# A change to a kernel

A Trainium2 kernel in raw Bass. Each change is traced through the code before it is run; then its result is given, and at the end why.

## The inputs

The reference program's inputs, by name, type and shape:

~~~text
x: float32 [4, 1024, 512]
cond_1024: float32 [4, 512]
L1_cond_Wx: float32 [512, 2048]
L1_cond_Wh: float32 [512, 2048]
L1_cond_b: float32 [2048]
L2_cond_W_f: float32 [512, 512]
L2_cond_b_f: float32 [512]
L2_cond_W_i: float32 [512, 512]
L2_cond_b_i: float32 [512]
L2_cond_W_h: float32 [512, 512]
L2_cond_b_h: float32 [512]
L3_cond_Wx: float32 [512, 2048]
L3_cond_Wh: float32 [512, 2048]
L3_cond_b: float32 [2048]
~~~

## The kernel

This version passes the check below.

~~~python
import concourse.bass as bass
from concourse import mybir
from contextlib import ExitStack
F32 = mybir.dt.float32
F16 = mybir.dt.float16
BF16 = mybir.dt.bfloat16
I32 = mybir.dt.int32
ALU = mybir.AluOpType
ACT = mybir.ActivationFunctionType
AX = mybir.AxisListType
B, T, D = 4, 1024, 512
P = 128
NC = D // P
Q = 32
NJ = P // Q
G4 = 4 * D
NG = 4 * NC
TB = T // P
U = 8
UB = U * B
ROUNDS = T // U
XCOLS = T * B
V = 4
VB = V * B
BETWEEN = 3
SUMS = NC * B
PREP = 6
XTAIL = 2 * UB
NF = NC // 2
RUNS = ((0, 3, 1), (0, 0, 3), (NF, 3, 1), (NF, 0, 3))
GA = NG // 2
USUAL = (2.0 ** -6, 1.0)
H_SCALE = 2.0 ** 7
W_TOP = 2.0 ** 13
BIG = 3.0e38
class Sems:
    def __init__(self, nc, ctx, prefix, names):
        self.h = {n: ctx.enter_context(nc.semaphore(prefix + n)) for n in names.split()}
    def __getitem__(self, n):
        return self.h[n]
def in_chip_order():
    at = 0
    for chunk, gate, n in RUNS:
        yield at, slice(gate, gate + n), slice(chunk, chunk + NF)
        at += n * NF
def load_weight(dst, src, sp, sem, chunks=range(NC)):
    v = src.rearrange("(k p) (g m) -> p k g m", p=P, g=4)
    for k in chunks:
        for at, gates, units in in_chip_order():
            n = (gates.stop - gates.start) * NF
            sp.dma_start(dst[:, k, at * P:(at + n) * P].rearrange("p (g m) -> p g m", m=NF * P),
                         v[:, k, gates, units.start * P:units.stop * P]).then_inc(sem, 16)
def load_and_sparsify(nc, m, x, cond, lstm_loads):
    with ExitStack() as ctx:
        s = Sems(nc, ctx, "a_", "x0 x1 cond weights id0 tp cpv cps one absd recs recl expd thd zs cum le "
                                "hot gat gate2 msk upd recp")
        tp = [ctx.enter_context(nc.psum_tensor(f"tp{i}", [P, 512], F32)) for i in range(8)]
        PART = 4
        ring = m.scratch[:, 0:2 * PART * D].rearrange("p (n d) -> p n d", d=D)
        w = [m.scratch[:, 2 * PART * D + i * T:2 * PART * D + (i + 1) * T] for i in range(8)]
        ax, pi, dd = w[0:4], w[4:6], w[6:8]
        gm = ctx.enter_context(nc.sbuf_tensor("gm", [P, 2, T], F32))
        mk = ctx.enter_context(nc.sbuf_tensor("mk", [P, 2, T + 1], F32))
        sm = m.small
        n_tiles = B * NC
        block = ctx.enter_context(nc.Block())
        def col(k, n):
            return sm[:, k * n_tiles + n:k * n_tiles + n + 1]
        def xt(n):
            b, c = divmod(n, NC)
            return m.xa[:, c, 0:XCOLS].rearrange("p (t b) -> p b t", b=B)[:, b, :]
        @block.sync
        def _(sp):
            for k in range(B * TB // PART):
                if k >= 2:
                    sp.wait_ge(s["tp"], PART * (k - 1))
                b, half = divmod(k, TB // PART)
                sp.dma_start(ring[:, (k % 2) * PART:(k % 2 + 1) * PART, :],
                             x[b, half * PART * P:(half + 1) * PART * P, :].rearrange("(n p) d -> p n d", p=P)).then_inc(s[f"x{k % 2}"], 16)
                if k == 1:
                    with nc.allow_non_contiguous_dma(reason="small vectors, features to partitions"):
                        for c in range(NC):
                            sp.dma_start(m.cond[:, c, :], cond[:, c * P:(c + 1) * P].rearrange("b p -> p b")).then_inc(s["cond"], 16)
            for dst, src in lstm_loads:
                load_weight(dst, src, sp, s["weights"])
            sp.wait_ge(s["weights"], 16 * len(RUNS) * NC * len(lstm_loads))
        @block.gpsimd
        def _(pool):
            nc.gpsimd.memset(m.ident[:], 0.0).then_inc(s["id0"], 1)
            pool.wait_ge(s["id0"], 1)
            nc.gpsimd.affine_select(out=m.ident[:], in_=m.ident[:], compare_op=ALU.not_equal, fill=1.0,
                                    base=0, pattern=[[-1, P]], channel_multiplier=1).then_inc(s["id0"], 1)
            nc.gpsimd.memset(m.eps[:], 1e-8)
            nc.gpsimd.memset(m.xa_all[:, NC * XCOLS:], 0.0).then_inc(s["one"], 1)
            for i in range(2, n_tiles + 3):
                if i - 2 < n_tiles:
                    n = i - 2
                    pool.wait_ge(s["le"], n + 1)
                    if n >= 2:
                        pool.wait_ge(s["gat"], n - 1)
                    nc.gpsimd.tensor_tensor(dd[n % 2], mk[:, n % 2, 0:T], mk[:, n % 2, 1:T + 1], ALU.subtract).then_inc(s["hot"], 1)
                if i >= 3:
                    n = i - 3
                    pool.wait_ge(s["msk"], n + 1)
                    nc.gpsimd.tensor_tensor(xt(n), xt(n), gm[:, n % 2, :], ALU.mult).then_inc(s["upd"], 1)
        @block.tensor
        def _(pe):
            pe.wait_ge(s["id0"], 2)
            for n in range(B * TB):
                if n % PART == 0:
                    k = n // PART
                    pe.wait_ge(s[f"x{k % 2}"], 16 * (k // 2 + 1))
                if n >= 8:
                    pe.wait_ge(s["cpv"] if n % 2 == 0 else s["cps"], (n - 8) // 2 + 1)
                for c in range(NC):
                    last = nc.tensor.transpose(tp[n % 8][:, c * P:(c + 1) * P], ring[:, n % (2 * PART), c * P:(c + 1) * P], m.ident[:])
                last.then_inc(s["tp"], 1)
        def out_of(n):
            b, tb = divmod(n, TB)
            dst = m.xa[:, :, 0:XCOLS].rearrange("p c (t b) -> p c b t", b=B)[:, :, b, tb * P:(tb + 1) * P]
            return dst, tp[n % 8][:].rearrange("p (c t) -> p c t", c=NC)
        @block.scalar
        def _(act):
            def absolute(n):
                if n % NC == 0:
                    act.wait_ge(s["cpv"], (n // NC + 1) * TB // 2)
                    act.wait_ge(s["cps"], (n // NC + 1) * TB // 2)
                if n >= 4:
                    act.wait_ge(s["msk"], n - 3)
                nc.scalar.activation(ax[n % 4], xt(n), ACT.Abs, accum_out=col(0, n)).then_inc(s["absd"], 1)
            def exponential(n):
                act.wait_ge(s["recs"], n + 1)
                if n >= 2:
                    act.wait_ge(s["le"], n - 1)
                nc.scalar.activation(pi[n % 2], ax[n % 4], ACT.Exp, scale=col(2, n), accum_out=col(3, n)).then_inc(s["expd"], 1)
            def thresholds(n):
                act.wait_ge(s["recp"], n + 1)
                nc.scalar.activation(pi[n % 2], pi[n % 2], ACT.Copy, scale=col(4, n)).then_inc(s["thd"], 1)
            for i in range(n_tiles + 2):
                b, c = divmod(i, NC)
                if c == 0 and b < B:
                    for n in range(b * TB + 1, (b + 1) * TB, 2):
                        act.wait_ge(s["tp"], n + 1)
                        dst, src = out_of(n)
                        nc.scalar.activation(dst, src, ACT.Copy).then_inc(s["cps"], 1)
                if i >= 2:
                    thresholds(i - 2)
                if i < n_tiles:
                    absolute(i)
                if 1 <= i <= n_tiles:
                    exponential(i - 1)
        @block.vector
        def _(dve):
            nc.vector.memset(m.one[:], 1.0).then_inc(s["zs"], 1)
            nc.vector.memset(mk[:, :, 0:1], 1.0).then_inc(s["zs"], 1)
            dve.wait_ge(s["zs"], 2)
            running = m.one[:].broadcast_to([P, T])
            def reciprocal(n):
                dve.wait_ge(s["absd"], n + 1)
                nc.vector.reciprocal(col(1, n), col(0, n)).then_inc(s["recl"], 1)
                dve.wait_ge(s["recl"], n + 1)
                nc.vector.tensor_scalar(col(2, n), col(1, n), 2.0, None, ALU.mult).then_inc(s["recs"], 1)
            def reciprocal_pi(n):
                dve.wait_ge(s["expd"], n + 1)
                nc.vector.reciprocal(col(4, n), col(3, n)).then_inc(s["recp"], 1)
            def cumulate(n):
                b, c = divmod(n, NC)
                dve.wait_ge(s["thd"], n + 1)
                nc.vector.tensor_tensor_scan(pi[n % 2], running, pi[n % 2], 0.0, ALU.mult, ALU.add).then_inc(s["cum"], 1)
                dve.wait_ge(s["cum"], n + 1)
                if n >= 2:
                    dve.wait_ge(s["hot"], n - 1)
                nc.vector.tensor_scalar(mk[:, n % 2, 1:T + 1], pi[n % 2], 0.001, m.cond[:, c, b:b + 1], ALU.add, ALU.is_le).then_inc(s["le"], 1)
            def mask(n):
                dve.wait_ge(s["hot"], n + 1)
                nc.vector.tensor_tensor_reduce(out=dd[n % 2], in0=dd[n % 2], in1=ax[n % 4], scale=1.0, scalar=0.0, op0=ALU.mult,
                                               op1=ALU.add, accum_out=col(5, n)).then_inc(s["gat"], 1)
                dve.wait_ge(s["gat"], n + 1)
                nc.vector.scalar_tensor_tensor(col(6, n), mk[:, n % 2, T:T + 1], BIG, col(5, n), ALU.mult, ALU.add).then_inc(s["gate2"], 1)
                dve.wait_ge(s["gate2"], n + 1)
                if n >= 2:
                    dve.wait_ge(s["upd"], n - 1)
                nc.vector.tensor_scalar(gm[:, n % 2, :], ax[n % 4], col(6, n), 1.0, ALU.is_ge, ALU.add).then_inc(s["msk"], 1)
            dve.wait_ge(s["cond"], 16 * NC)
            for i in range(n_tiles + 3):
                b, c = divmod(i, NC)
                if c == 0 and b < B:
                    for n in range(b * TB, (b + 1) * TB, 2):
                        dve.wait_ge(s["tp"], n + 1)
                        dst, src = out_of(n)
                        nc.vector.tensor_copy(dst, src).then_inc(s["cpv"], 1)
                if i < n_tiles:
                    reciprocal(i)
                if 2 <= i < n_tiles + 2:
                    cumulate(i - 2)
                if 1 <= i <= n_tiles:
                    reciprocal_pi(i - 1)
                if i >= 3:
                    mask(i - 3)
def lstm(nc, m, tag, x_all, weights, wh, b, wh_there, also_load=()):
    with ExitStack() as ctx:
        s = Sems(nc, ctx, tag, "bias biasd biasp exponent usual sxb xh xscaled xhi xw sq vmax root prep zero br0 ones amaxk amax amaxall cond dbl hi lo next "
                               "gates_a tr_a to_a pre_a preo_a g_a pr_a c_a tc_a hi_a h_a "
                               "gates_b tr_b to_b pre_b preo_b g_b pr_b c_b tc_b hi_b h_b xadd "
                               + " ".join(f"wh{k}" for k in range(wh_there, NC)))
        sbt = lambda n, shape, dt=F32: ctx.enter_context(nc.sbuf_tensor(tag + n, shape, dt))
        pst = lambda n: ctx.enter_context(nc.psum_tensor(tag + n, [P, 512], F32))
        M = NF * B
        H = sbt("H", [P, V, NC, Q], F16)
        HH = sbt("HH", [P, 2, V, NC * B])
        XC = sbt("XC", [P, NC, VB])
        SXB = sbt("SXB", [P, NC, VB])
        XH = sbt("XH", [P, 2, NC, Q], F16)
        ONES = sbt("ONES", [P, Q], BF16)
        BR = sbt("BR", [P, NJ, NG * Q], BF16)
        BF = sbt("BF", [NJ, NG * Q])
        BP = sbt("BP", [NJ, 3, NG * Q], BF16)
        GT = sbt("GT", [P, NG, Q])
        CS = sbt("CS", [P, NC, B])
        one_sig = sbt("one_sig", [P, 1])
        low, one_less, em = sbt("low", [P, 1]), sbt("one_less", [P, 1]), sbt("em", [P, 1])
        amaxk = sbt("amaxk", [P, 2 * NC])
        sums = sbt("sums", [P, SUMS])
        amax, amaxall = sbt("amax", [P, 2]), sbt("amaxall", [P, 2])
        usual_i = sbt("usual_i", [P, 1], I32)
        root, e2, rcp, rcpm, sc, sch, sx, common, inv, half_inv = (
            sbt(n, [P, 1]) for n in ("root", "e2", "rcp", "rcpm", "sc", "sch", "sx", "common", "inv", "half_inv"))
        class Half:
            def __init__(self, name, chunk):
                at = 0 if chunk == 0 else GA
                self.ks = range(chunk, chunk + NF)
                self.chunks = slice(chunk, chunk + NF)
                self.cols = slice(chunk * B, (chunk + NF) * B)
                self.banks = [pst(f"P{name}{i}") for i in range(2)]
                self.at, self.gif, self.o = at, (at, at + 3 * NF), (at + 3 * NF, at + 4 * NF)
                pre, state = pst("PRE" + name), sbt("GB" + name, [P, 6 * M])
                self.pre_gif, self.pre_o = pre[:, 0:3 * M], pre[:, 3 * M:4 * M]
                blocks = state[:].rearrange("p (n m) -> p n m", m=M)
                self.tanhs = state[:].rearrange("p (n two m) -> p n two m", two=2, m=M)[:, :, 0, :]
                self.i_f, self.g_c, self.c = self.tanhs[:, 1:3, :], blocks[:, 0:2, :], blocks[:, 1, :]
                self.products = sbt("PR" + name, [P, 2, M])[:]
                self.tanh_c = pst("TC" + name)[:, 0:M]
                self.sig_o = sbt("SIGO" + name, [P, M])
        first, second = Half("A", 0), Half("B", NF)
        wx_sb, stage, w16, wx16, junk = weights
        xt = x_all[:, 0:NC * XCOLS].rearrange("p (c n) -> p c n", c=NC)
        xt_ahead = x_all[:, 2 * VB:2 * VB + NC * XCOLS].rearrange("p (c n) -> p c n", c=NC)
        block = ctx.enter_context(nc.Block())
        tile_cols = lambda w, k, j, lo, hi: w[:, k, :].rearrange("p (gc j i) -> p gc j i", j=NJ, i=Q)[:, lo:hi, j, :]
        by_unit = lambda a: a.rearrange("p (c b) -> p c b", b=B)
        g_cols = lambda w, k: w[:, k, :].rearrange("p (h n) -> p h n", h=2)[:, :, 0:NF * P]
        parts = lambda a: a.rearrange("p c (u s b) -> p c u s b", s=2, b=B)
        def wh_arrived(eng, chunks=range(NC)):
            for k in chunks:
                if k >= wh_there:
                    eng.wait_ge(s[f"wh{k}"], 16 * len(RUNS))
        @block.sync
        def _(sp):
            for k in range(wh_there, NC):
                load_weight(stage, wh, sp, s[f"wh{k}"], [k])
            with nc.allow_non_contiguous_dma(reason="the bias in the order of the column tiles"):
                v = b.rearrange("(g c j i) -> j g c i", g=4, j=NJ, i=Q)
                for at, gates, units in in_chip_order():
                    for g in range(gates.start, gates.stop):
                        here = (at + (g - gates.start) * NF) * Q
                        sp.dma_start(BF[:, here:here + NF * Q].rearrange("p (c i) -> p c i", c=NF),
                                     v[:, g, units, :]).then_inc(s["bias"], 16)
            sp.wait_ge(s["br0"], 1)
            for part in range(3):
                sp.wait_ge(s["biasd"], 3 + 2 * part - (part == 2))
                for j in range(NJ):
                    sp.dma_start(BR[part:part + 1, j, :], BP[j:j + 1, part, :]).then_inc(s["biasp"], 16)
            for dst, src in also_load:
                sp.dma_start(dst, src).then_inc(s["next"], 16)
            sp.wait_ge(s["biasp"], 16 * 3 * NJ)
            if also_load:
                sp.wait_ge(s["next"], 16 * len(also_load))
        @block.gpsimd
        def _(pool):
            def parts_of_x(x, buf, n):
                by_step = lambda a: a.rearrange("p c (u b) -> p c u b", b=B)
                hi, lo = parts(XH[:, buf])[:, :, :, 0, :], parts(XH[:, buf])[:, :, :, 1, :]
                nc.gpsimd.tensor_tensor(XC[:], x, SXB[:], ALU.mult).then_inc(s["xscaled"], 1)
                nc.gpsimd.tensor_tensor(hi, by_step(x), by_step(SXB[:]), ALU.mult).then_inc(s["xhi"], 1)
                pool.wait_ge(s["xscaled"], n)
                pool.wait_ge(s["xhi"], n)
                nc.gpsimd.tensor_tensor(lo, by_step(XC[:]), hi, ALU.subtract).then_inc(s["xh"], 1)
            nc.gpsimd.memset(BR[:], 0.0).then_inc(s["br0"], 1)
            nc.gpsimd.memset(ONES[:], 0.0).then_inc(s["ones"], 1)
            nc.gpsimd.memset(HH[:], 0.0).then_inc(s["xadd"], 2)
            pool.wait_ge(s["ones"], 1)
            nc.gpsimd.memset(ONES[0:3, :].rearrange("p (u s b) -> p u s b", s=2, b=B)[:, :, 0, :], 1.0).then_inc(s["ones"], 1)
            for k in range(NC):
                pool.wait_ge(s["amaxk"], k + 1)
                nc.gpsimd.tensor_scalar(g_cols(stage, k), g_cols(stage, k), 2.0, None, ALU.mult).then_inc(s["dbl"], 1)
            for k in range(NC):
                pool.wait_ge(s["amaxk"], NC + k + 1)
                nc.gpsimd.tensor_scalar(g_cols(wx_sb, k), g_cols(wx_sb, k), 2.0, None, ALU.mult).then_inc(s["dbl"], 1)
            pool.wait_ge(s["amax"], 2)
            nc.gpsimd.partition_all_reduce(amaxall[:], amax[:], P, bass.bass_isa.ReduceOp.max).then_inc(s["amaxall"], 1)
            pool.wait_ge(s["sxb"], 2)
            for n in range(2):
                if n:
                    pool.wait_ge(s["xh"], n)
                parts_of_x(xt[:, :, n * VB:(n + 1) * VB], n, n + 1)
            with pool.Fori(0, ROUNDS) as r:
                for v in range(2):
                    done = pool.snap(r * 2 + (v + 1))
                    pool.wait_ge(s["xw"], done)
                    pool.wait_ge(s["xh"], pool.snap(r * 2 + (v + 2)))
                    parts_of_x(xt_ahead[:, :, bass.ds(r * UB + v * VB, VB)], v, pool.snap(r * 2 + (v + 3)))
                    ready = pool.snap(r * U + (v * V + V + 1))
                    pool.wait_ge(s["h_a"], ready)
                    pool.wait_ge(s["h_b"], ready)
                    here = xt[:, :, bass.ds(r * UB + v * VB, VB)].rearrange("p c (u b) -> p c u b", b=B)
                    nc.gpsimd.tensor_tensor(here, here, HH[:, v].rearrange("p u (c b) -> p c u b", b=B), ALU.add).then_inc(s["xadd"], 1)
        @block.tensor
        def _(pe):
            half_cols = lambda half: slice(half.at * Q, (half.at + GA) * Q)
            def bias_product(half, buf):
                for j in range(NJ):
                    nc.tensor.matmul(half.banks[buf][Q * j:Q * (j + 1), 0:GA * Q], ONES[:], BR[:, j, half_cols(half)],
                                     start=True, stop=False, skip_group_check=True)
            def x_product(half, buf, k, part):
                for j in range(NJ):
                    last = nc.tensor.matmul(half.banks[buf][Q * j:Q * (j + 1), 0:GA * Q], XH[:, buf, k, :],
                                            wx16[:, k, part, j, half_cols(half)], start=False, stop=False, skip_group_check=True)
                return last
            def h_product(half, buf, u, k, part):
                rows = 2 * B * (u + 1)
                for j in range(NJ):
                    last = nc.tensor.matmul(half.banks[buf][Q * j:Q * j + rows, 0:GA * Q], H[:, u, k, 0:rows],
                                            w16[:, part, k, j, half_cols(half)], start=False,
                                            stop=(k == NC - 1 and part == 1), skip_group_check=True)
                return last
            x_order = [(half, k, part) for half in (first, second) for k in range(NC) for part in range(2)]
            of_first = [(k, part) for k in first.ks for part in range(2)]
            of_second = [(k, part) for k in second.ks for part in range(2)]
            in_between, rest = of_first[:BETWEEN], of_first[BETWEEN:]
            pe.wait_ge(s["biasp"], 16 * 3 * NJ)
            pe.wait_ge(s["ones"], 2)
            bias_product(first, 0)
            bias_product(second, 0)
            wh_arrived(pe)
            pe.wait_ge(s["dbl"], NC)
            pe.wait_ge(s["cond"], 1)
            for k in range(NC):
                for half in (first, second):
                    for j in range(NJ):
                        last = nc.tensor.matmul(half.banks[0][Q * j:Q * j + B, 0:GA * Q], CS[:, k, :],
                                                tile_cols(stage, k, j, half.at, half.at + GA),
                                                start=False, stop=False, skip_group_check=True)
                last.then_inc(s["cond"], 1)
            pe.wait_ge(s["hi"], 2 * NC)
            pe.wait_ge(s["lo"], 2 * NC)
            pe.wait_ge(s["xh"], 1)
            for half, k, part in x_order:
                last = x_product(half, 0, k, part)
            last.then_inc(s["xw"], 1)
            with pe.Fori(0, ROUNDS) as r:
                for v in range(2):
                    for u in range(V):
                        now = pe.snap(r * U + (v * V + u + 1))
                        pe.wait_ge(s["h_a"], now)
                        for k, part in of_first:
                            h_product(first, v, u, k, part)
                        for k, part in in_between:
                            h_product(second, v, u, k, part)
                        pe.wait_ge(s["h_b"], now)
                        for k, part in of_second:
                            last = h_product(first, v, u, k, part)
                        last.then_inc(s["gates_a"], 1)
                        for k, part in rest + of_second:
                            last = h_product(second, v, u, k, part)
                        last.then_inc(s["gates_b"], 1)
                        if u == 0:
                            pe.wait_ge(s["xh"], pe.snap(r * 2 + (v + 2)))
                            bias_product(first, 1 - v)
                            bias_product(second, 1 - v)
                        for half, k, part in x_order[4 * u:4 * u + 4]:
                            last = x_product(half, 1 - v, k, part)
                        if u == V - 1:
                            last.then_inc(s["xw"], 1)
        @block.scalar
        def _(act):
            for n in range(SUMS):
                piece = slice(n * T, (n + 1) * T)
                if n >= 8:
                    act.wait_ge(s["sq"], n - 7)
                nc.scalar.activation(junk[:, n % 8, :], x_all[:, piece], ACT.Square, accum_out=sums[:, n:n + 1]).then_inc(s["sq"], 1)
            act.wait_ge(s["amaxall"], 1)
            nc.scalar.activation(root[:], amaxall[:, 1:2], ACT.Sqrt).then_inc(s["root"], 1)
            act.wait_ge(s["prep"], PREP)
            act.wait_ge(s["sq"], SUMS)
            wh_arrived(act)
            for k in range(NC):
                act.wait_ge(s["dbl"], k + 1)
                for j in range(NJ):
                    last = nc.scalar.activation(w16[:, 0, k, j, :].rearrange("p (gc i) -> p gc i", i=Q),
                                                tile_cols(stage, k, j, 0, NG), ACT.Copy, scale=sch[:])
                last.then_inc(s["hi"], 1)
            for k in range(NC):
                act.wait_ge(s["dbl"], NC + k + 1)
                act.wait_ge(s["lo"], k + 1)
                act.wait_ge(s["cond"], k + 2)
                for j in range(NJ):
                    last = nc.scalar.activation(wx16[:, k, 0, j, :].rearrange("p (gc i) -> p gc i", i=Q),
                                                tile_cols(wx_sb, k, j, 0, NG), ACT.Copy, scale=sc[:])
                last.then_inc(s["hi"], 1)
            def steps(scale, half_scale):
                nc.scalar.activation(one_sig[:], m.eps[:], ACT.Sigmoid)
                with act.Fori(0, ROUNDS) as r:
                    for u in range(U):
                        now = act.snap(r * U + (u + 1))
                        act.wait_ge(s["pre_a"], now)
                        nc.scalar.activation(first.tanhs, first.pre_gif.rearrange("p (n m) -> p n m", n=3), ACT.Tanh,
                                             scale=half_scale).then_inc(s["g_a"], 1)
                        act.wait_ge(s["preo_a"], now)
                        nc.scalar.activation(first.sig_o[:], first.pre_o, ACT.Sigmoid, scale=scale)
                        act.wait_ge(s["c_a"], now)
                        nc.scalar.activation(first.tanh_c, first.c, ACT.Tanh, scale=0.5).then_inc(s["tc_a"], 1)
                        act.wait_ge(s["pre_b"], now)
                        nc.scalar.activation(second.tanhs, second.pre_gif.rearrange("p (n m) -> p n m", n=3), ACT.Tanh,
                                             scale=half_scale).then_inc(s["g_b"], 1)
                        act.wait_ge(s["preo_b"], now)
                        nc.scalar.activation(second.sig_o[:], second.pre_o, ACT.Sigmoid, scale=scale)
                        act.wait_ge(s["c_b"], now)
                        nc.scalar.activation(second.tanh_c, second.c, ACT.Tanh, scale=0.5).then_inc(s["tc_b"], 1)
            act.wait_ge(s["usual"], 1)
            usual = act.value_load(usual_i[0:1, 0:1], min_val=0, max_val=1)
            with act.If(usual != 0):
                steps(1.0 / (W_TOP * H_SCALE), 0.5 / (W_TOP * H_SCALE))
            with act.Else():
                steps(inv[:], half_inv[:])
        @block.vector
        def _(dve):
            nc.vector.memset(first.c, 0.0).then_inc(s["zero"], 1)
            nc.vector.memset(second.c, 0.0).then_inc(s["zero"], 1)
            nc.vector.memset(H[:], 0.0).then_inc(s["zero"], 1)
            nc.vector.memset(SXB[:], 1.0).then_inc(s["sxb"], 1)
            for k in range(NC):
                wh_arrived(dve, [k])
                nc.vector.tensor_reduce(amaxk[:, k:k + 1], stage[:, k, :], AX.X, ALU.max, apply_absolute_value=True).then_inc(s["amaxk"], 1)
            for k in range(NC):
                nc.vector.tensor_reduce(amaxk[:, NC + k:NC + k + 1], wx_sb[:, k, :], AX.X, ALU.max, apply_absolute_value=True).then_inc(s["amaxk"], 1)
            dve.wait_ge(s["amaxk"], 2 * NC)
            nc.vector.tensor_reduce(amax[:, 0:1], amaxk[:], AX.X, ALU.max, apply_absolute_value=True).then_inc(s["amax"], 1)
            dve.wait_ge(s["sq"], SUMS)
            nc.vector.tensor_reduce(amax[:, 1:2], sums[:], AX.X, ALU.max, apply_absolute_value=True).then_inc(s["amax"], 1)
            dve.wait_ge(s["bias"], 16 * 8)
            g_bias = BF[:].rearrange("p (h n) -> p h n", h=2)[:, :, 0:NF * Q]
            nc.vector.tensor_scalar(g_bias, g_bias, 2.0, None, ALU.mult).then_inc(s["biasd"], 1)
            dve.wait_ge(s["amaxall"], 1)
            nc.vector.tensor_scalar(e2[:].bitcast(I32), amaxall[:, 0:1].bitcast(I32), 0x7F800000, None, ALU.bitwise_and).then_inc(s["exponent"], 1)
            dve.wait_ge(s["exponent"], 1)
            nc.vector.tensor_scalar(e2[:], e2[:], 2.0 ** -80, 2.0 ** 80, ALU.max, ALU.min).then_inc(s["exponent"], 1)
            dve.wait_ge(s["exponent"], 2)
            nc.vector.tensor_scalar(low[:], e2[:], USUAL[0], None, ALU.is_ge).then_inc(s["exponent"], 1)
            dve.wait_ge(s["exponent"], 3)
            nc.vector.scalar_tensor_tensor(low[:], e2[:], USUAL[1], low[:], ALU.is_le, ALU.mult).then_inc(s["exponent"], 1)
            nc.vector.tensor_scalar(one_less[:], e2[:], -1.0, 1.0, ALU.mult, ALU.add).then_inc(s["exponent"], 1)
            dve.wait_ge(s["exponent"], 5)
            nc.vector.scalar_tensor_tensor(e2[:], one_less[:], low[:], e2[:], ALU.mult, ALU.add).then_inc(s["exponent"], 1)
            dve.wait_ge(s["root"], 1)
            nc.vector.tensor_scalar(em[:].bitcast(I32), root[:].bitcast(I32), 0x7F800000, None, ALU.bitwise_and).then_inc(s["exponent"], 1)
            dve.wait_ge(s["exponent"], 7)
            nc.vector.tensor_scalar(em[:], em[:], H_SCALE, 2.0 ** 40, ALU.max, ALU.min).then_inc(s["exponent"], 1)
            dve.wait_ge(s["exponent"], 8)
            nc.vector.scalar_tensor_tensor(low[:], em[:], H_SCALE, low[:], ALU.is_le, ALU.mult).then_inc(s["exponent"], 1)
            nc.vector.reciprocal(rcp[:], e2[:]).then_inc(s["exponent"], 1)
            nc.vector.reciprocal(rcpm[:], em[:]).then_inc(s["exponent"], 1)
            dve.wait_ge(s["exponent"], 11)
            nc.vector.tensor_copy(usual_i[:], low[:]).then_inc(s["usual"], 1)
            nc.vector.tensor_scalar(sc[:], rcp[:], W_TOP, None, ALU.mult).then_inc(s["prep"], 1)
            nc.vector.tensor_scalar(sx[:], rcpm[:], H_SCALE * H_SCALE, None, ALU.mult).then_inc(s["prep"], 1)
            nc.vector.tensor_scalar(sch[:], rcpm[:], rcp[:], W_TOP * H_SCALE, ALU.mult, ALU.mult).then_inc(s["prep"], 1)
            nc.vector.tensor_scalar(common[:], rcpm[:], rcp[:], W_TOP * H_SCALE * H_SCALE, ALU.mult, ALU.mult).then_inc(s["prep"], 1)
            nc.vector.tensor_scalar(inv[:], em[:], e2[:], 1.0 / (W_TOP * H_SCALE * H_SCALE), ALU.mult, ALU.mult).then_inc(s["prep"], 1)
            nc.vector.tensor_scalar(half_inv[:], em[:], e2[:], 0.5 / (W_TOP * H_SCALE * H_SCALE), ALU.mult, ALU.mult).then_inc(s["prep"], 1)
            dve.wait_ge(s["prep"], PREP)
            nc.vector.tensor_scalar(CS[:].rearrange("p c b -> p (c b)"), m.cond[:].rearrange("p c b -> p (c b)"), common[:], None,
                                    ALU.mult).then_inc(s["cond"], 1)
            dve.wait_ge(s["sxb"], 1)
            nc.vector.tensor_scalar(SXB[:], SXB[:], sx[:], None, ALU.mult).then_inc(s["sxb"], 1)
            dve.wait_ge(s["biasd"], 1)
            nc.vector.tensor_scalar(BF[:], BF[:], common[0:NJ, :], None, ALU.mult).then_inc(s["biasd"], 1)
            dve.wait_ge(s["biasd"], 2)
            nc.vector.tensor_copy(BP[:, 0, :], BF[:]).then_inc(s["biasd"], 1)
            dve.wait_ge(s["biasd"], 3)
            nc.vector.tensor_tensor(BF[:], BF[:], BP[:, 0, :], ALU.subtract).then_inc(s["biasd"], 1)
            dve.wait_ge(s["biasd"], 4)
            nc.vector.tensor_copy(BP[:, 1, :], BF[:]).then_inc(s["biasd"], 1)
            dve.wait_ge(s["biasd"], 5)
            nc.vector.tensor_tensor(BP[:, 2, :], BF[:], BP[:, 1, :], ALU.subtract).then_inc(s["biasd"], 1)
            for k in range(NC):
                dve.wait_ge(s["hi"], k + 1)
                for j in range(NJ):
                    view = lambda part: w16[:, part, k, j, :].rearrange("p (gc i) -> p gc i", i=Q)
                    last = nc.vector.scalar_tensor_tensor(view(1), tile_cols(stage, k, j, 0, NG), sch[:], view(0), ALU.mult, ALU.subtract)
                last.then_inc(s["lo"], 1)
            for k in range(NC):
                dve.wait_ge(s["hi"], NC + k + 1)
                for j in range(NJ):
                    view = lambda part: wx16[:, k, part, j, :].rearrange("p (gc i) -> p gc i", i=Q)
                    last = nc.vector.scalar_tensor_tensor(view(1), tile_cols(wx_sb, k, j, 0, NG), sc[:], view(0), ALU.mult, ALU.subtract)
                last.then_inc(s["lo"], 1)
            dve.wait_ge(s["zero"], 3)
            nc.vector.memset(H[:, 0, 0:NF], 0.0).then_inc(s["h_a"], 1)
            nc.vector.memset(H[:, 0, NF:], 0.0).then_inc(s["h_b"], 1)
            def transposed(half, v, cols):
                lo, hi = cols
                return nc.vector.transpose(GT[:, lo:hi, :].rearrange("p g n -> p (g n)"), half.banks[v][:, (lo - half.at) * Q:(hi - half.at) * Q])
            def both_parts(dst, u, cols):
                lo, hi = cols
                at = 2 * B * u
                return nc.vector.tensor_tensor(by_unit(dst), GT[:, lo:hi, at:at + B], GT[:, lo:hi, at + B:at + 2 * B], ALU.add)
            def multiply(half):
                return nc.vector.scalar_tensor_tensor(half.products, half.i_f, 1.0, half.g_c, ALU.add, ALU.mult)
            def new_c(half):
                return nc.vector.scalar_tensor_tensor(half.c, half.products[:, 1, :], 0.5, half.products[:, 0, :], ALU.mult, ALU.add)
            def next_h(half, u):
                at = 2 * B * ((u + 1) % V)
                return H[:, (u + 1) % V, half.chunks, at:at + 2 * B]
            def whole_h(half, v, u):
                return nc.vector.tensor_tensor(HH[:, v, u, half.cols], half.sig_o[:], half.tanh_c, ALU.mult)
            def high_h(half, u):
                return nc.vector.scalar_tensor_tensor(next_h(half, u)[:, :, 0:B], by_unit(half.sig_o[:]), H_SCALE, by_unit(half.tanh_c),
                                                      ALU.mult, ALU.mult)
            def low_h(half, v, u):
                nxt = next_h(half, u)
                return nc.vector.scalar_tensor_tensor(nxt[:, :, B:2 * B], by_unit(HH[:, v, u, half.cols]), H_SCALE, nxt[:, :, 0:B],
                                                      ALU.mult, ALU.subtract)
            with dve.Fori(0, ROUNDS) as r:
                for v in range(2):
                    for u in range(V):
                        now = dve.snap(r * U + (v * V + u + 1))
                        if u == 0:
                            dve.wait_ge(s["xadd"], dve.snap(r * 2 + (v + 1)))
                        dve.wait_ge(s["gates_a"], now)
                        transposed(first, v, first.gif).then_inc(s["tr_a"], 1)
                        transposed(first, v, first.o).then_inc(s["to_a"], 1)
                        dve.wait_ge(s["tr_a"], now)
                        both_parts(first.pre_gif, u, first.gif).then_inc(s["pre_a"], 1)
                        dve.wait_ge(s["gates_b"], now)
                        transposed(second, v, second.gif).then_inc(s["tr_b"], 1)
                        dve.wait_ge(s["g_a"], now)
                        multiply(first).then_inc(s["pr_a"], 1)
                        dve.wait_ge(s["to_a"], now)
                        both_parts(first.pre_o, u, first.o).then_inc(s["preo_a"], 1)
                        dve.wait_ge(s["pr_a"], now)
                        new_c(first).then_inc(s["c_a"], 1)
                        dve.wait_ge(s["tr_b"], now)
                        both_parts(second.pre_gif, u, second.gif).then_inc(s["pre_b"], 1)
                        transposed(second, v, second.o).then_inc(s["to_b"], 1)
                        dve.wait_ge(s["tc_a"], now)
                        whole_h(first, v, u)
                        high_h(first, u).then_inc(s["hi_a"], 1)
                        dve.wait_ge(s["g_b"], now)
                        multiply(second).then_inc(s["pr_b"], 1)
                        dve.wait_ge(s["to_b"], now)
                        both_parts(second.pre_o, u, second.o).then_inc(s["preo_b"], 1)
                        dve.wait_ge(s["hi_a"], now)
                        low_h(first, v, u).then_inc(s["h_a"], 1)
                        dve.wait_ge(s["pr_b"], now)
                        new_c(second).then_inc(s["c_b"], 1)
                        dve.wait_ge(s["tc_b"], now)
                        whole_h(second, v, u)
                        high_h(second, u).then_inc(s["hi_b"], 1)
                        dve.wait_ge(s["hi_b"], now)
                        low_h(second, v, u).then_inc(s["h_b"], 1)
            dve.wait_ge(s["xadd"], 2 * ROUNDS + 2)
def gated_scan(nc, m, biases2, pad, weights, wx, wh, ahead):
    with ExitStack() as ctx:
        s = Sems(nc, ctx, "g_", "next tw cw z f i gs rg fn inm ni ln one lc ex0 ex1 sn hid sum out small")
        sbt = lambda n, shape, dt=F32: ctx.enter_context(nc.sbuf_tensor("g_" + n, shape, dt))
        banks = [ctx.enter_context(nc.psum_tensor(f"g_z{i}", [P, 512], F32)) for i in range(8)]
        TBB = P * B
        natural = m.natural_weights()
        wt = m.scratch[:, 0:3 * NC * D].rearrange("p (w k h) -> p w k h", w=3, k=NC)
        F = sbt("F", [P, 2, TBB])
        I = sbt("I", [P, 2, TBB])
        GS = sbt("GS", [P, TBB])
        LC = sbt("LC", [P, 2, T + 1])
        ni_buf = [m.scratch[:, 3 * NC * D + i * XCOLS:3 * NC * D + (i + 1) * XCOLS] for i in range(2)]
        items = [(c, n) for c in range(NC) for n in range(TB)]
        block = ctx.enter_context(nc.Block())
        row = lambda a, b: a.rearrange("p (t b) -> p b t", b=B)[:, b, :]
        lr = lambda c: m.xb[:, c, 0:XCOLS]
        def blocks_and_scans(on_block, on_first, on_second):
            for c, n in items:
                if c < NC:
                    on_block(c, n, c * TB + n)
                if 0 < c < NC:
                    (on_second if n % 2 else on_first)(c - 1, n // 2, (c - 1) * B + n // 2)
            c = NC - 1
            on_first(c, 0, c * B)
            for b in range(B):
                if b + 1 < B:
                    on_first(c, b + 1, c * B + b + 1)
                on_second(c, b, c * B + b)
        @block.sync
        def _(sp):
            with nc.allow_non_contiguous_dma(reason="small vectors, features to partitions"):
                for dst, src in biases2:
                    sp.dma_start(dst, src).then_inc(s["small"], 16)
            sp.wait_ge(s["small"], 16 * len(biases2))
            sp.wait_ge(s["z"], 3 * NC * TB)
            sp.wait_ge(s["out"], (NC - 1) * B)
            load_weight(weights[0], wx, sp, s["next"])
            load_weight(weights[1], wh, sp, s["next"], range(ahead))
            sp.wait_ge(s["next"], 16 * len(RUNS) * (NC + ahead))
        @block.gpsimd
        def _(pool):
            nc.gpsimd.memset(pad, 0.0)
            for q in range(NC * B):
                c, b = divmod(q, B)
                pool.wait_ge(s["sum"], q + 1)
                nc.gpsimd.tensor_tensor(row(lr(c), b), row(lr(c), b), row(m.xa[:, c, 0:XCOLS], b), ALU.add).then_inc(s["out"], 1)
        @block.tensor
        def _(pe):
            for n in range(3 * NC):
                w, k = divmod(n, NC)
                if n >= 8:
                    pe.wait_ge(s["cw"], n - 7)
                for h in range(NC):
                    last = nc.tensor.transpose(banks[n % 8][:, h * P:(h + 1) * P], natural[:, w * NC + h, k * P:(k + 1) * P], m.ident[:])
                last.then_inc(s["tw"], 1)
            pe.wait_ge(s["cw"], 3 * NC)
            for n in range(NC * TB):
                c, blk = divmod(n, TB)
                if n >= 2:
                    pe.wait_ge(s["f"], n - 1)
                    pe.wait_ge(s["i"], n - 1)
                    pe.wait_ge(s["ni"], n - 1)
                for w in range(3):
                    for k in range(NC):
                        last = nc.tensor.matmul(banks[w * 2 + n % 2][:], wt[:, w, k, c * P:(c + 1) * P],
                                                m.xa[:, k, blk * TBB:(blk + 1) * TBB], start=(k == 0), stop=(k == NC - 1))
                    last.then_inc(s["z"], 1)
        @block.scalar
        def _(act):
            act.wait_ge(s["small"], 16 * len(biases2))
            def gates(c, blk, n):
                act.wait_ge(s["z"], 3 * n + 1)
                if n >= 2:
                    act.wait_ge(s["ni"], n - 1)
                nc.scalar.activation(F[:, n % 2], banks[n % 2][:], ACT.Sigmoid, bias=m.bias2[:, 0, c:c + 1]).then_inc(s["f"], 1)
                act.wait_ge(s["z"], 3 * n + 2)
                nc.scalar.activation(I[:, n % 2], banks[2 + n % 2][:], ACT.Sigmoid, bias=m.bias2[:, 1, c:c + 1]).then_inc(s["i"], 1)
                act.wait_ge(s["fn"], n + 1)
                nc.scalar.activation(lr(c)[:, blk * TBB:(blk + 1) * TBB], F[:, n % 2], ACT.Ln, bias=m.eps[:]).then_inc(s["ln"], 1)
            def exponentials(c, b, q):
                act.wait_ge(s["lc"], q + 1)
                lc = LC[:, q % 2]
                nc.scalar.activation(row(lr(c), b), lc[:, 0:T], ACT.Exp, scale=-1.0, bias=lc[:, T:T + 1]).then_inc(s["ex0"], 1)
                act.wait_ge(s["ex0"], q + 1)
                nc.scalar.activation(lc[:, 1:T + 1], lc[:, 1:T + 1], ACT.Exp).then_inc(s["ex1"], 1)
            blocks_and_scans(gates, exponentials, lambda c, b, q: None)
        @block.vector
        def _(dve):
            nc.vector.memset(LC[:, :, 0:1], 0.0).then_inc(s["one"], 1)
            for n in range(3 * NC):
                w, k = divmod(n, NC)
                dve.wait_ge(s["tw"], n + 1)
                nc.vector.tensor_copy(wt[:, w, k, :], banks[n % 8][:]).then_inc(s["cw"], 1)
            dve.wait_ge(s["one"], 1)
            dve.wait_ge(s["small"], 16 * len(biases2))
            running = m.one[:].broadcast_to([P, T])
            def ratios(c, blk, n):
                f, i = F[:, n % 2], I[:, n % 2]
                dve.wait_ge(s["f"], n + 1)
                dve.wait_ge(s["i"], n + 1)
                nc.vector.scalar_tensor_tensor(GS[:], f, 1e-8, i, ALU.add, ALU.add).then_inc(s["gs"], 1)
                dve.wait_ge(s["gs"], n + 1)
                nc.vector.reciprocal(GS[:], GS[:]).then_inc(s["rg"], 1)
                dve.wait_ge(s["rg"], n + 1)
                nc.vector.tensor_tensor(f, f, GS[:], ALU.mult).then_inc(s["fn"], 1)
                nc.vector.tensor_tensor(i, i, GS[:], ALU.mult).then_inc(s["inm"], 1)
                dve.wait_ge(s["inm"], n + 1)
                dve.wait_ge(s["z"], 3 * n + 3)
                if blk == 0 and c >= 2:
                    dve.wait_ge(s["hid"], (c - 1) * B)
                nc.vector.scalar_tensor_tensor(ni_buf[c % 2][:, blk * TBB:(blk + 1) * TBB], banks[4 + n % 2][:],
                                               m.bias2[:, 2, c:c + 1], i, ALU.add, ALU.mult).then_inc(s["ni"], 1)
            def log_scan(c, b, q):
                dve.wait_ge(s["ln"], (c + 1) * TB)
                if q >= 2:
                    dve.wait_ge(s["sum"], q - 1)
                nc.vector.tensor_tensor_scan(LC[:, q % 2, 1:T + 1], running, row(lr(c), b), 0.0, ALU.mult, ALU.add).then_inc(s["lc"], 1)
            def hidden_scan(c, b, q):
                ni = row(ni_buf[c % 2], b)
                dve.wait_ge(s["ni"], (c + 1) * TB)
                dve.wait_ge(s["ex0"], q + 1)
                nc.vector.tensor_tensor(ni, ni, row(lr(c), b), ALU.mult).then_inc(s["sn"], 1)
                dve.wait_ge(s["sn"], q + 1)
                nc.vector.tensor_tensor_scan(row(lr(c), b), running, ni, 0.0, ALU.mult, ALU.add).then_inc(s["hid"], 1)
                dve.wait_ge(s["hid"], q + 1)
                dve.wait_ge(s["ex1"], q + 1)
                nc.vector.scalar_tensor_tensor(row(lr(c), b), LC[:, q % 2, 1:T + 1], m.cond[:, c, b:b + 1], row(lr(c), b),
                                               ALU.mult, ALU.add).then_inc(s["sum"], 1)
            blocks_and_scans(ratios, log_scan, hidden_scan)
def store(nc, m, out):
    with ExitStack() as ctx:
        s = Sems(nc, ctx, "s_", "tp cpv cps out")
        tp = [ctx.enter_context(nc.psum_tensor(f"s_tp{i}", [P, 512], F32)) for i in range(8)]
        xo = m.xa_all[:, 0:B * TB * D].rearrange("p (n d) -> p n d", d=D)
        block = ctx.enter_context(nc.Block())
        @block.tensor
        def _(pe):
            for n in range(B * TB):
                b, tb = divmod(n, TB)
                if n >= 8:
                    pe.wait_ge(s["cpv"] if n % 2 == 0 else s["cps"], (n - 8) // 2 + 1)
                for c in range(NC):
                    src = m.xb[:, c, 0:XCOLS].rearrange("p (t b) -> p b t", b=B)[:, b, tb * P:(tb + 1) * P]
                    last = nc.tensor.transpose(tp[n % 8][:, c * P:(c + 1) * P], src, m.ident[:])
                last.then_inc(s["tp"], 1)
        @block.vector
        def _(dve):
            for n in range(0, B * TB, 2):
                dve.wait_ge(s["tp"], n + 1)
                nc.vector.tensor_copy(xo[:, n, :], tp[n % 8][:]).then_inc(s["cpv"], 1)
        @block.scalar
        def _(act):
            for n in range(1, B * TB, 2):
                act.wait_ge(s["tp"], n + 1)
                nc.scalar.activation(xo[:, n, :], tp[n % 8][:], ACT.Copy).then_inc(s["cps"], 1)
        @block.sync
        def _(sp):
            for n in range(0, B * TB, 2):
                b, tb = divmod(n, TB)
                sp.wait_ge(s["cpv"], n // 2 + 1)
                sp.wait_ge(s["cps"], n // 2 + 1)
                sp.dma_start(out[b, tb * P:(tb + 2) * P, :].rearrange("(n p) d -> p n d", p=P), xo[:, n:n + 2, :]).then_inc(s["out"], 16)
            sp.wait_ge(s["out"], 16 * (B * TB // 2))
class Memory:
    def __init__(self, nc, ctx):
        sbt = lambda n, shape: ctx.enter_context(nc.sbuf_tensor(n, shape, F32))
        self.xa_all = sbt("xa", [P, NC * XCOLS + XTAIL])
        self.xb_all = sbt("xb", [P, NC * XCOLS + XTAIL])
        self.scratch = sbt("scratch", [P, 14 * T])
        self.xa = self.xa_all[:, 0:NC * XCOLS].rearrange("p (c n) -> p c n", c=NC)
        self.xb = self.xb_all[:, 0:NC * XCOLS].rearrange("p (c n) -> p c n", c=NC)
        self.ident = sbt("ident", [P, P])
        self.cond = sbt("cond", [P, NC, B])
        self.bias2 = sbt("bias2", [P, 3, NC])
        self.eps = sbt("eps", [P, 1])
        self.one = sbt("one", [P, 1])
        self.small = sbt("small", [P, 7 * B * NC])
    def natural_weights(self):
        return self.scratch[:, NC * G4:NC * G4 + 3 * NC * D].rearrange("p (n d) -> p n d", d=D)
    def lstm_weights(self, region):
        half = NC * G4
        fp32 = [region[:, i * half:(i + 1) * half].rearrange("p (k n) -> p k n", k=NC) for i in range(2)]
        parts = self.scratch[:, 0:half].bitcast(F16).rearrange("p (s k j n) -> p s k j n", s=2, k=NC, j=NJ)
        x_parts = fp32[1].rearrange("p k n -> p (k n)").bitcast(F16).rearrange("p (k s j n) -> p k s j n", s=2, k=NC, j=NJ)
        return fp32 + [parts, x_parts, self.scratch[:, 0:8 * T].rearrange("p (n t) -> p n t", n=8)]
def program(nc, x, cond, wx1, wh1, b1, wf, bf, wi, bi, wh, bh, wx3, wh3, b3, out):
    with ExitStack() as ctx:
        m = Memory(nc, ctx)
        units = lambda b: b.rearrange("(c p) -> p c", p=P)
        weights1, weights3 = m.lstm_weights(m.xb_all), m.lstm_weights(m.xa_all)
        ahead = ((NC - 1) * XCOLS - NC * G4) // G4
        natural = m.natural_weights()
        load_and_sparsify(nc, m, x, cond, [(weights1[0], wx1), (weights1[1], wh1)])
        lstm(nc, m, "p_", m.xa_all, weights1, wh1, b1, NC,
             also_load=[(natural[:, w * NC:(w + 1) * NC, :], a.rearrange("(h p) d -> p h d", p=P)) for w, a in enumerate((wf, wi, wh))])
        gated_scan(nc, m, [(m.bias2[:, w, :], units(b)) for w, b in enumerate((bf, bi, bh))], m.xb_all[:, NC * XCOLS:],
                   weights3, wx3, wh3, ahead)
        lstm(nc, m, "q_", m.xb_all, weights3, wh3, b3, ahead)
        store(nc, m, out)
_INS = ['x', 'cond_1024', 'L1_cond_Wx', 'L1_cond_Wh', 'L1_cond_b', 'L2_cond_W_f', 'L2_cond_b_f', 'L2_cond_W_i',
        'L2_cond_b_i', 'L2_cond_W_h', 'L2_cond_b_h', 'L3_cond_Wx', 'L3_cond_Wh', 'L3_cond_b']
def kernel(**inputs):
    import numpy as _np
    import concourse.bacc as _bacc
    from concourse import mybir as _mybir
    from concourse.bass_utils import run_bass_kernel_spmd as _run
    nc = _bacc.Bacc("TRN2", target_bir_lowering=False, num_devices=1)
    arrays, args = {}, []
    for name in _INS:
        a = _np.ascontiguousarray(inputs[name])
        arrays[f"in_{name}_dram"] = a
        args.append(nc.dram_tensor(f"in_{name}_dram", a.shape, _mybir.dt.from_np(a.dtype), kind="ExternalInput").ap())
    args.append(nc.dram_tensor("out_0_dram", (B, T, D), _mybir.dt.float32, kind="ExternalOutput").ap())
    program(nc, *args)
    r = _run(nc, [arrays], core_ids=[0])
    return r.results[0]["out_0_dram"]
~~~

## The check

Each version is built for the chip and then run in the instruction-level simulator with its race detector on. The run must end, and the outputs must be finite and agree with the reference within bounds. A version can fail by a data race, a semaphore race, a deadlock, NaN or inf, wrong values, a read of memory that it has not written, or a refusal by the build. The simulator fills memory that was never written with NaN and refuses most reads of bytes that still belong to an earlier tile.

## Change 1, to the kernel above

~~~diff
--- before.py
+++ after.py
@@ -200,7 +200,7 @@
 def lstm(nc, m, tag, x_all, weights, wh, b, wh_there, also_load=()):
     with ExitStack() as ctx:
         s = Sems(nc, ctx, tag, "bias biasd biasp exponent usual sxb xh xscaled xhi xw sq vmax root prep zero br0 ones amaxk amax amaxall cond dbl hi lo next "
-                               "gates_a tr_a to_a pre_a preo_a g_a pr_a c_a tc_a hi_a h_a "
+                               "gates_a tr_a pre_a g_a pr_a c_a tc_a hi_a h_a "
                                "gates_b tr_b to_b pre_b preo_b g_b pr_b c_b tc_b hi_b h_b xadd "
                                + " ".join(f"wh{k}" for k in range(wh_there, NC)))
         sbt = lambda n, shape, dt=F32: ctx.enter_context(nc.sbuf_tensor(tag + n, shape, dt))
@@ -234,7 +234,8 @@
                 self.banks = [pst(f"P{name}{i}") for i in range(2)]
                 self.at, self.gif, self.o = at, (at, at + 3 * NF), (at + 3 * NF, at + 4 * NF)
                 pre, state = pst("PRE" + name), sbt("GB" + name, [P, 6 * M])
-                self.pre_gif, self.pre_o = pre[:, 0:3 * M], pre[:, 3 * M:4 * M]
+                self.pre_gif, self.pre_o = (pre[:, 0:3 * M], None) if chunk == 0 else (pre[:, M:4 * M], pre[:, 4 * M:5 * M])
+                self.pre = pre
                 blocks = state[:].rearrange("p (n m) -> p n m", m=M)
                 self.tanhs = state[:].rearrange("p (n two m) -> p n two m", two=2, m=M)[:, :, 0, :]
                 self.i_f, self.g_c, self.c = self.tanhs[:, 1:3, :], blocks[:, 0:2, :], blocks[:, 1, :]
@@ -242,6 +243,8 @@
                 self.tanh_c = pst("TC" + name)[:, 0:M]
                 self.sig_o = sbt("SIGO" + name, [P, M])
         first, second = Half("A", 0), Half("B", NF)
+        assert first.o[1] == second.gif[0]
+        first.pre_o, pre_o_and_gif, o_and_gif = second.pre[:, 0:M], second.pre[:, 0:4 * M], (first.o[0], second.gif[1])
         wx_sb, stage, w16, wx16, junk = weights
         xt = x_all[:, 0:NC * XCOLS].rearrange("p (c n) -> p c n", c=NC)
         xt_ahead = x_all[:, 2 * VB:2 * VB + NC * XCOLS].rearrange("p (c n) -> p c n", c=NC)
@@ -415,11 +418,10 @@
                         act.wait_ge(s["pre_a"], now)
                         nc.scalar.activation(first.tanhs, first.pre_gif.rearrange("p (n m) -> p n m", n=3), ACT.Tanh,
                                              scale=half_scale).then_inc(s["g_a"], 1)
-                        act.wait_ge(s["preo_a"], now)
+                        act.wait_ge(s["pre_b"], now)
                         nc.scalar.activation(first.sig_o[:], first.pre_o, ACT.Sigmoid, scale=scale)
                         act.wait_ge(s["c_a"], now)
                         nc.scalar.activation(first.tanh_c, first.c, ACT.Tanh, scale=0.5).then_inc(s["tc_a"], 1)
-                        act.wait_ge(s["pre_b"], now)
                         nc.scalar.activation(second.tanhs, second.pre_gif.rearrange("p (n m) -> p n m", n=3), ACT.Tanh,
                                              scale=half_scale).then_inc(s["g_b"], 1)
                         act.wait_ge(s["preo_b"], now)
@@ -538,27 +540,25 @@
                             dve.wait_ge(s["xadd"], dve.snap(r * 2 + (v + 1)))
                         dve.wait_ge(s["gates_a"], now)
                         transposed(first, v, first.gif).then_inc(s["tr_a"], 1)
-                        transposed(first, v, first.o).then_inc(s["to_a"], 1)
+                        transposed(first, v, first.o)
                         dve.wait_ge(s["tr_a"], now)
                         both_parts(first.pre_gif, u, first.gif).then_inc(s["pre_a"], 1)
                         dve.wait_ge(s["gates_b"], now)
                         transposed(second, v, second.gif).then_inc(s["tr_b"], 1)
                         dve.wait_ge(s["g_a"], now)
                         multiply(first).then_inc(s["pr_a"], 1)
-                        dve.wait_ge(s["to_a"], now)
-                        both_parts(first.pre_o, u, first.o).then_inc(s["preo_a"], 1)
+                        dve.wait_ge(s["tr_b"], now)
+                        both_parts(pre_o_and_gif, u, o_and_gif).then_inc(s["pre_b"], 1)
                         dve.wait_ge(s["pr_a"], now)
                         new_c(first).then_inc(s["c_a"], 1)
-                        dve.wait_ge(s["tr_b"], now)
-                        both_parts(second.pre_gif, u, second.gif).then_inc(s["pre_b"], 1)
                         transposed(second, v, second.o).then_inc(s["to_b"], 1)
+                        dve.wait_ge(s["to_b"], now)
+                        both_parts(second.pre_o, u, second.o).then_inc(s["preo_b"], 1)
                         dve.wait_ge(s["tc_a"], now)
                         whole_h(first, v, u)
                         high_h(first, u).then_inc(s["hi_a"], 1)
                         dve.wait_ge(s["g_b"], now)
                         multiply(second).then_inc(s["pr_b"], 1)
-                        dve.wait_ge(s["to_b"], now)
-                        both_parts(second.pre_o, u, second.o).then_inc(s["preo_b"], 1)
                         dve.wait_ge(s["hi_a"], now)
                         low_h(first, v, u).then_inc(s["h_a"], 1)
                         dve.wait_ge(s["pr_b"], now)
~~~

### Trace

1. The diff, hunk by hunk.
   - Semaphores: `to_a` and `preo_a` leave the list.
   - `Half`: for chunk 0, `pre_gif` is columns 0:3M of bank PREA and `pre_o` is `None`. For chunk NF, `pre_gif` is M:4M and `pre_o` is 4M:5M of bank PREB. `self.pre` is new.
   - After the halves: an assert, then `first.pre_o` = PREB 0:M, `pre_o_and_gif` = PREB 0:4M, and `o_and_gif`.
   - ScalarE: the wait before the first half's sigmoid becomes `pre_b`. The later `pre_b` wait goes.
   - VectorE: the first half's o transpose loses its increment. One add now writes first.o and second.gif together. `second.pre_o` is written earlier, before the waits on `tc_a` and `g_b`.

2. Shapes. NC=4, NF=2, B=4, M=8, NG=16, GA=8, so first.gif=(0,6), first.o=(6,8), second.gif=(8,14), second.o=(14,16). The assert compares 8 with 8. `o_and_gif` is (6,14): eight blocks of 4 columns, 32 values, and `pre_o_and_gif` is 4M=32 columns. Blocks 6 and 7 land in PREB 0:8, which is `first.pre_o`. Blocks 8 to 13 land in 8:32, which is `second.pre_gif`. Blocks 14 and 15 go to 32:40. All lie inside 512 columns, and the widths agree.

3. Names. `first.pre_o` is `None` only until the line after the assert that follows `Half("B", NF)`; the engine blocks are traced later. No remaining line uses `to_a` or `preo_a`: ScalarE's `preo_a` wait and VectorE's `to_a` wait are both gone. `pre_b` is still incremented once per step and `preo_b` once per step, so the value `now` (1, 2, ... 1024) still matches each wait.

4. Is GT[6:8] complete when the merged add reads it? `transposed(first, v, first.o)` has no increment. The add waits `tr_b >= now`, raised by `transposed(second, v, second.gif)`, a later VectorE instruction. The Trainium skill says, on its VectorE page, that a consecutive read-after-write needs a semaphore or an intervening op, and elsewhere that VectorE is strict FIFO. Here several ops intervene, among them both_parts(first gif), the second transpose and `multiply(first)`, and the wait is on completion of a later instruction in that FIFO. GT[8:14] is covered by `tr_b` directly. This closes at `dve.wait_ge(s["tr_b"], now)`.

5. Can the new waits form a cycle? At step 1, TensorE raises `gates_a` and `gates_b` from the initial `h_a` = `h_b` = 1. VectorE raises `pre_a`; ScalarE answers with `g_a`, then waits `pre_b`. VectorE passes `g_a`, multiplies, passes `tr_b` and raises `pre_b`, needing nothing further from ScalarE. It then raises `c_a`, `to_b` and `preo_b`, and waits `tc_a`. ScalarE does the sigmoid, passes `c_a` and raises `tc_a`, then `g_b`. VectorE passes both and reaches `h_a`, then `c_b`; ScalarE passes `preo_b` and `c_b`, and raises `tc_b`. Step 2 and step 1024 repeat this with larger values. There is no cycle.

6. Is PREB free when the next merged add starts? At step n+1 that add waits `g_a >= n+1`. ScalarE raises it after its step n reads of PREB 0:M, M:4M and 4M:5M, since those are earlier in its FIFO and `tc_b` of step n follows them. The bytes are free across the step boundary.

7. Who touches PREB within one step? PREB is one whole bank: eight PSUM tensors of 512 fp32 (four `banks`, two PRE, two TC) fill the eight banks. The VectorE order is:
   `both_parts(pre_o_and_gif, u, o_and_gif).then_inc(s["pre_b"], 1)`, `new_c(first)`, `transposed(second, v, second.o)`, `dve.wait_ge(s["to_b"], now)`, `both_parts(second.pre_o, u, second.o).then_inc(s["preo_b"], 1)`.
   The ScalarE order is:
   `act.wait_ge(s["pre_b"], now)`, sigmoid of `first.pre_o` (read of PREB 0:8), wait `c_a`, tanh into TCA, tanh of `second.pre_gif` (read of PREB 8:32).
   The ScalarE reads use columns 0:32 and the VectorE write uses columns 32:40, so no bytes overlap.

8. Does anything order that VectorE write against those ScalarE reads? After `pre_b`, the write waits only on `pr_a` (VectorE's own) and `to_b` (VectorE's own). No ScalarE semaphore is waited on between `g_a`, which precedes both reads, and the write. The first later one is `tc_a`, after the write; `g_b`, which marks the end of the `second.pre_gif` read, comes later still. In the opposite direction, ScalarE does not wait `preo_b` until after both reads. So the write at step 1, u=0, is unordered with the sigmoid of `first.pre_o` and with the tanh of `second.pre_gif`.

9. Does the lack of byte overlap save it? The PSUM page of the Trainium skill says that ScalarE and VectorE touching one bank and one 32-partition quadrant at the same time raise `PSUM_COLLISION`, even at disjoint columns, and that guarding must be by bank and quadrant rather than by address. Both accesses span all 128 partitions, so all four quadrants are shared. In the version before the change the write of `second.pre_o` followed `dve.wait_ge(s["g_b"], now)`, and the only PREB reader before it was the tanh that raises `g_b`; likewise `first.pre_o` was written after `g_a`. Both orderings by bank are lost for this write. The finding stands.

10. Is the overlap merely theoretical? ScalarE is released by `pre_b` and starts the sigmoid; VectorE meanwhile runs `new_c` and a small transpose before the write. After `c_a`, ScalarE runs tanh_c and then the `second.pre_gif` tanh, while VectorE does the transpose and the write. The intervals are of like size, so overlap is plausible; the absence of an ordering edge holds on every schedule.

11. The remaining places. The second half's o transpose still ends before `h_a`, so TensorE's `in_between` products into `second.banks[v]` for the next step remain ordered behind it. `sig_o` of the first half is read by `whole_h` after `tc_a`, which follows the sigmoid in ScalarE's FIFO. PREA now holds only the gif columns: written before `pre_a`, read before `g_a`. VectorE's write into PSUM is fp32 with both inputs from GT in SBUF, which is legal.

12. Weighing. Shapes, counts, progress and GT ordering hold, and the values would be right if the accesses did not meet. The one fault is the `second.pre_o` write into PREB with ScalarE reads of the same bank left unordered, from the first step on. The forecast is a PSUM bank conflict reported as a data race. The doubt that remains is whether the detector works by bank for disjoint columns, and the check's wording of bank conflicts supports that it does.

Verdict before the run: it fails with a data race (chance of passing: 12 in 100).

### Result

The version failed with a data race.

~~~text
PsumBankConflict: PSUM bank conflict (core 0): DVE WRITE(p_PREB) and the earlier Activation READ(p_PREB) both use PSUM bank 6, partitions 0-31, and nothing orders them: the earlier instruction is Activation instruction #118 and engine DVE is only synchronized with Activation instructions through #115.
Prior Instruction I-1899 : ACT Activation out=[dt.float32@p_GBB_set:[[48, 128], [16, 3], [1, 8]]] in=[dt.float32@p_PREB_set+8:[[512, 128], [1, 24]], 0, 0.000000476837158203125, 0] func=ActivationFunctionType.Tanh  update:S[p_g_b]++1
Current Instruction I-2246 : DVE TensorTensor wait:S[p_to_b]>=R[DVE_tmp_2229] out=[dt.float32@p_PREB_set+32:[[512, 128], [1, 8]]] in=[dt.float32@p_GT_set+448:[[512, 128], [32, 2], [1, 4]], dt.float32@p_GT_set+452:[[512, 128], [32, 2], [1, 4]]] op=AluOpType.add  update:S[p_preo_b]++1
~~~

## Trying a fix

Step 8 already found it. The DVE write at p_PREB+32 is `second.pre_o`; Activation #118 reads p_PREB+8, `second.pre_gif`, and raises p_g_b. DVE is synchronized only through #115. The early add set it off and has to follow `g_b`, which also covers the first sigmoid.

~~~diff
--- before.py
+++ after.py
@@ -553,6 +553,4 @@
                         new_c(first).then_inc(s["c_a"], 1)
                         transposed(second, v, second.o).then_inc(s["to_b"], 1)
-                        dve.wait_ge(s["to_b"], now)
-                        both_parts(second.pre_o, u, second.o).then_inc(s["preo_b"], 1)
                         dve.wait_ge(s["tc_a"], now)
                         whole_h(first, v, u)
@@ -560,4 +558,6 @@
                         dve.wait_ge(s["g_b"], now)
                         multiply(second).then_inc(s["pr_b"], 1)
+                        dve.wait_ge(s["to_b"], now)
+                        both_parts(second.pre_o, u, second.o).then_inc(s["preo_b"], 1)
                         dve.wait_ge(s["hi_a"], now)
                         low_h(first, v, u).then_inc(s["h_a"], 1)
~~~

The write now follows `g_b`, raised after both earlier ScalarE reads of PREB, and ScalarE reads `second.pre_o` only after `preo_b`. The merged add stays. ScalarE reaches `g_b` without needing `preo_b`, so no cycle appears, and all counts stay the same. The next merged add follows `g_a`, behind the last sigmoid. What remains is a second fault hidden by the first, such as the GT ordering through `tr_b`, which looks sound. Chance of passing: 95 in 100.

The patched version passed the check.

The pass confirms that the `g_b` wait orders the write after both reads; the patched version was not run on a chip. The patch cures the fault by putting this write back in its original place. It gives up only the change's earlier write of `second.pre_o`, before the waits on `tc_a` and `g_b`. The merged add, the moved `pre_b` wait and the two dropped semaphores stay.

## Why change 1 failed

The deciding rule is on the PSUM page of the Trainium skill: guard PSUM by bank and quadrant, not by address. Before the change `dve.wait_ge(s["g_b"], now)` stood in front of this write. That page measured ScalarE reads against VectorE writes colliding at disjoint columns, so on a chip the failing version could raise `PSUM_COLLISION` and read wrong data if the accesses overlap in time (not run).

The trace in hindsight. Steps 8 and 9 decided it. Two remarks in the trace are false, though neither changes the verdict. Step 9 says that both orderings are lost for this write, but only the one by `g_b` is: VectorE still waits on `g_a` before it. Step 12 leans on the check's wording of bank conflicts, but the check as printed does not mention them. The result settles the doubt in step 12: the checker does work by bank for disjoint columns. It does not settle step 10, whether the two overlap in time on a chip. Step 8 also named the sigmoid read of `first.pre_o`; the message names only the tanh, and the patched version orders both reads before the write through `g_b`.

To carry over. When VectorE writes to PSUM are moved earlier or results are packed into one bank, list every access, read or write, that another engine makes to that bank in the same 32-partition quadrants, and check that semaphore waits order each one before or after the write, even if the columns are disjoint. For a ScalarE read that comes before the write, a semaphore raised by the read or by a later ScalarE compute instruction (not a nop) serves.
